# A change to a kernel

A Trainium2 kernel in raw Bass. Each change is traced through the code before it is run; then its result is given, and at the end why.

## The inputs

From the reference program:

~~~python
kernel_name = 'mk_decoder_postln_d1_seqx_r4_4f0264'
~~~

The reference program's inputs, by name, type and shape:

~~~text
x: float32 [1, 2048, 256]
ctx_1024: float32 [1, 1601, 256]
L0_attn_rotation_params: float32 [16, 16]
L0_attn_entangle_params: float32 [16, 16]
L0_xattn_Wq: float32 [256, 256]
L0_xattn_bq: float32 [256]
L0_xattn_Wk: float32 [256, 256]
L0_xattn_bk: float32 [256]
L0_xattn_Wv: float32 [256, 256]
L0_xattn_bv: float32 [256]
L0_xattn_Wo: float32 [256, 256]
L0_xattn_bo: float32 [256]
L0_ffn_weight_q: int8 [256, 256]
L0_ffn_weight_scale: float32 [256]
L0_ffn_bias: float32 [256]
~~~

## The kernel

This version passes the check below. Parts that the changes do not touch are left out, as marked.

~~~python
from contextlib import ExitStack
import math
import numpy as np
import concourse.bass as bass
from concourse import mybir
P = 128
F32 = mybir.dt.float32
BF16 = mybir.dt.bfloat16
I32 = mybir.dt.int32
ALU = mybir.AluOpType
ACT = mybir.ActivationFunctionType
AX = mybir.AxisListType
L, D, H, DH = 2048, 256, 16, 16
NT = L // P
LC = 1601
NCT = (LC + P - 1) // P
CT = D // P
ROWS = 6 * DH
KROWS = ROWS + 3
RING = 4
LOOPS = 3
UNITS = 16
AHEAD = 20
CHUNK = 512
NF = 9
EPS = 1e-5
TOPK = int(2 * math.log(L))
NEG = -3.0e38
ROUND = 1.5 * 2.0 ** 23
C1, S1, R2 = math.cos(math.pi / 8), math.sin(math.pi / 8), math.sqrt(0.5)
K_PARTS = [(0, 3, 0), (48, 2, 0), (80, 1, 0)]
Q_PARTS = [(0, 1, 0), (16, 1, 0), (32, 1, 0), (48, 1, 1), (64, 1, 1), (80, 1, 2)]
LOADS = len(K_PARTS) + len(Q_PARTS)
def tables():
    f1 = np.arange(NF)
    a, b = np.arange(P), np.arange(P)
    ang = 2 * np.pi * ((a[:, None, None] * (f1[None, :, None] + 16 * b[None, None, :])) % L) / L
    c, s = np.cos(ang), np.sin(ang)
    t1 = np.stack([c, s, -s], axis=2)
    t2 = np.stack([c.transpose(2, 1, 0), s.transpose(2, 1, 0)], axis=2)
    wt = np.where((f1 == 0) | (f1 == 8), 1.0, 2.0)
    ang16 = 2 * np.pi * ((f1[:, None] * np.arange(16)[None, :]) % 16) / 16
    w16 = np.stack([np.cos(ang16), -np.sin(ang16)], 1) * wt[:, None, None] / (L * D)
    e16 = np.stack([np.cos(ang16), np.sin(ang16)], 1) * wt[:, None, None] / L
    sgn = np.where(a < 64, 1.0, -1.0)
    sel = np.zeros((P, 68))
# ... lines 47 to 56 left out
def decoder_layer(nc, A, out):
    ctx = ExitStack()
    base = (nc.sbuf_base + 31) // 32 * 32
    KB = 1024
    names = [0]
    def sb(off, shape, dt=F32):
        names[0] += 1
        return nc.alloc_sbuf_tensor_at(f"t{names[0]}", shape, dt, offset=base + off)
    O_X, O_Y, O_KV, O_KQ = 0, 16 * KB, 32 * KB, 64 * KB
    O_SP, O_P, O_OSB, O_V = 88 * KB, 120 * KB, 136 * KB, 140 * KB
    O_T1, O_T2, O_FR, O_S = 146 * KB, 160 * KB, 170 * KB, 186 * KB
    class Region:
        def __init__(self, at, end):
            self.at, self.end = at, end
        def __call__(self, shape, dt=F32):
            size = int(np.prod(shape[1:])) * {F32: 4, BF16: 2, I32: 4}[dt]
            t = sb(self.at, shape, dt)
            self.at += (size + 31) // 32 * 32
            assert base + self.at <= base + self.end, (self.at, self.end)
            return t
# ... lines 77 to 88 left out
    o_ring = [O_KQ, O_KQ + 8 * KB, O_KQ + 16 * KB, O_Y]
    k_ring = [sb(o, [P, L], BF16) for o in o_ring]
    q_ring = [sb(o + 4 * KB, [P, L], BF16) for o in o_ring]
    probs = [sb(O_P + 2 * KB * n, [P, CHUNK]) for n in range(8)]
    o_sb = [sb(O_OSB + 2 * KB * n, [P, CHUNK]) for n in range(2)]
    v_ring = [sb(O_Y + 8 * KB + 2 * KB * b, [P, NT, 32]) for b in range(RING)]
    kv = sb(O_KV, [P, NT, 2 * D])
# ... lines 96 to 117 left out
    ones_row = small([1, P])
    mx, negm, mrest = small([P, 2, NT, 2]), small([P, NT]), small([P, NT])
    msplit, mT, recip = small([P, 8, NT], BF16), small([3 * NT, P], BF16), small([P, 2, 4, 4])
    csum, gvec, bb, extra = small([P, CT]), small([P, CT]), small([1, 1]), small([1, 1])
# ... lines 122 to 136 left out
    TILE_OF = [0, 8] + [t for n in range(1, 8) for t in (n, 16 - n)]
    GROUPS = 4
# ... lines 139 to 144 left out
    ps = ctx.enter_context(nc.psum_tensor("ps", [P, 8, CHUNK], F32))
    mx_ps = [ps[:, 0:2, :], ps[:, 2:4, :]]
    def ex_bank(c, wide):
        return ps[:, c - 2 if wide and c >= 2 else 4 + c % 2, :]
    o_ps = [ps[:, 6 + n, :] for n in range(2)]
    out_t = [ps[:, 6 + n, 0:NT * 17].rearrange("p (s c d) -> p s c d", s=4, d=17) for n in range(2)]
    mt_ps = [ps[:, 6 + n, 384:448].bitcast(BF16) for n in range(2)]
    ks = nc.dram_tensor("k_parts", [3, D, L], BF16, kind="Internal").ap()
    qs = nc.dram_tensor("q_parts", [3, D, L], BF16, kind="Internal").ap()
    sems = {}
    def S(name):
        if name not in sems:
            sems[name] = ctx.enter_context(nc.semaphore(name))
        return sems[name]
    HALF = L // 2
    PIECES = [(0, 0, slice(0, HALF)), (1, 0, slice(0, HALF)), (0, 0, slice(HALF, L)), (1, 0, slice(HALF, L)),
              (0, 1, slice(0, L)), (1, 1, slice(0, L))]
    CTX_BANKS = (4, 5, 7)
    kq_loaded = [S(f"kq_loaded{b}") for b in range(RING)]
    m_rows = [S(f"m_rows{b}") for b in range(RING)]
    parts_out = [S(f"parts_out{c}") for c in range(CT)]
    SLOT_R = {0: 0, 8: 1, 4: 2, 2: 4, 6: 5, 1: 8, 7: 9, 3: 10, 5: 11}
    SLOT_I = {4: 3, 2: 6, 6: 7, 1: 12, 7: 13, 3: 14, 5: 15}
    X_ORDER = [0, 8, 4, 1, 7, 3, 5, 2, 6]
    F_ORDER = [0, 8, 4, 2, 6, 1, 7, 3, 5]
    slot = [zs_a[:, n, :] for n in range(14)] + [zs_b[:, n, :] for n in range(16)]
    F1, F2, G1, G3, SA1, SA2, SB1, SB2 = slot[22:30]
    O = {4: c_big[:, 4, :], 1: y1[:, 4, :], 2: y1[:, 5, :], 3: y1[:, 6, :], 5: y1[:, 7, :], 6: y1[:, 8, :], 7: y1[:, 9, :]}
    SD = c_big[:, 5, :]
    block = ctx.enter_context(nc.Block())
    def load(sp, b, h):
        for r, n, m in K_PARTS:
            sp.dma_start(k_ring[b][r:r + DH * n, :], ks[m:m + n, bass.ds(h * DH, DH), :]).then_inc(kq_loaded[b], 16)
        for r, n, m in Q_PARTS:
            sp.dma_start(q_ring[b][r:r + DH * n, :], qs[m:m + n, bass.ds(h * DH, DH), :]).then_inc(kq_loaded[b], 16)
    def rows(sp, b, h):
        sp.wait_ge(S("mT_copied"), h + 1)
        sp.dma_start(q_ring[b][ROWS:KROWS, :].rearrange("p (t i) -> p t i", i=P), mT[:, :]).then_inc(m_rows[b], 16)
    @block.sync
    def _(sp):
# ... lines 185 to 191 left out
        for m in range(3):
            if m < 2:
                sp.wait_ge(S(f"part{m + 1}_ready"), 4)
            else:
                sp.wait_ge(S("part3_k"), 2)
            for r, n, first in K_PARTS:
                if first <= m < first + n:
                    sp.dma_start(k_ring[0][r + DH * m:r + DH * m + DH, :], parts[3 + m][0:DH, 0, :])\
                      .then_inc(S("first_loaded"), 16)
            if m == 2:
                sp.wait_ge(S("part3_q"), 2)
            for r, _, part in Q_PARTS:
                if part == m:
                    sp.dma_start(q_ring[0][r:r + DH, :], parts[m][0:DH, 0, :]).then_inc(S("first_loaded"), 16)
        def send_parts(c):
            for n in range(6):
                dst = ks if n >= 3 else qs
                sp.dma_start(dst[n % 3, c * P:(c + 1) * P, :], parts[n][:, c, :]).then_inc(parts_out[c], 16)
        send_parts(0)
# ... lines 211 to 229 left out
        sp.dma_start(tab_inv[:, :, :, :], A["tab_inv"]).then_inc(S("tabs_in"), 16)
        def step(it, hb, more_rows, more_loads):
            h = it * RING + hb
            if more_rows:
                rows(sp, (hb + 1) % RING, h + 1)
            if more_loads:
                sp.wait_ge(S("quads_done"), (h + 1) * UNITS + 2)
                load(sp, hb % RING, h + RING)
        with sp.Fori(0, LOOPS) as it:
            for hb in range(RING):
                step(it, hb, True, True)
        for hb in range(H - LOOPS * RING):
            h = LOOPS * RING + hb
            step(LOOPS, hb, h + 1 < H, h + RING < H)
        sp.wait_ge(S("corr_tiles"), 1)
        sp.dma_start(c_row[0:1, :].rearrange("p (t i) -> p t i", i=P), c_tiles[:, :]).then_inc(S("corr_sb"), 16)
# ... lines 246 to 249 left out
        for k in range(GROUPS):
# ... lines 251 to 254 left out
            while tiles:
                n = 2 if len(tiles) > 1 and tiles[1] == tiles[0] + 1 else 1
                r = slice(tiles[0], tiles[0] + n)
                sp.dma_start(o_v[:, r, :], x3[:, r, :]).then_inc(S("stored"), 16)
# ... lines 259 to 261 left out
    def _(pe):
        pe.sem_inc(S("quads_done"), 2)
        pe.wait_ge(S("weights_in"), 16)
        pe.wait_ge(S("cols_in"), 16)
        for e in range(CT):
            for half, (wl, wr) in enumerate(((wkT, wqT), (wvT, wo))):
                for c in range(CT):
                    pe.matmul(ps[:, e, half * D:(half + 1) * D], wl[:, c, e * P:(e + 1) * P], wr[:, c, :],
                              start=(c == 0), stop=(c == CT - 1))
        for half, (bl, wr) in enumerate(((bkc, wqT), (bvc, wo))):
            for c in range(CT):
                pe.matmul(ps[0:1, 2, half * D:(half + 1) * D], bl[:, c:c + 1], wr[:, c, :],
                          start=(c == 0), stop=(c == CT - 1))
        for e in range(CT):
            for c in range(CT):
                pe.matmul(ps[:, 3, e:e + 1], wkT[:, c, e * P:(e + 1) * P], bqc[:, c:c + 1],
                          start=(c == 0), stop=(c == CT - 1))
        for c in range(CT):
            last = pe.matmul(ps[0:1, 3, 4:5], bkc[:, c:c + 1], bqc[:, c:c + 1], start=(c == 0), stop=(c == CT - 1))
        last.then_inc(S("fold_ps"), 1)
        pe.wait_ge(S("ones_set"), 1)
        pe.wait_ge(S("fold_sb"), 3)
        pe.matmul(ps[:, 6, :], ones_row[0:1, :], bias_row[0:1, :], start=True, stop=True).then_inc(S("fold_ps"), 1)
        def context(n):
            t, half, c = n // 4, n // 2 % 2, n % 2
            if n == 0:
                pe.wait_ge(S("ctx_in"), 16)
            if n % 4 == 0 and t >= 3:
                pe.wait_ge(S("kv_sb"), t - 2)
            m = min(P, LC - t * P)
            last = pe.matmul(ps[0:m, CTX_BANKS[t % 3], half * D:(half + 1) * D], ctxT[:, c, t * P:t * P + m],
                             ab[:, c, half * D:(half + 1) * D], start=(c == 0), stop=(c == CT - 1))
            if n % 4 == 3:
                last.then_inc(S("kv_ps"), 1)
        def maxima(b, half, tile, use, n):
            if n == 0:
                pe.wait_ge(S("mx_free"), use + 1)
            k0 = half * 1024 + n * CHUNK
            ins = pe.matmul(mx_ps[half][:, n, :], q_ring[b][0:ROWS, tile * P:(tile + 1) * P],
                            k_ring[b][0:ROWS, k0:k0 + CHUNK], start=True, stop=True)
            if n == 1:
                ins.then_inc(S("mx_ready"), 1)
        def turn_maxima(h, bank):
            pe.wait_ge(S("split_ready"), h + 1)
            pe.transpose(mt_ps[bank], msplit[:, :, :].rearrange("p m t -> p (m t)"), identb[:, :])\
              .then_inc(S("mT_ready"), 1)
        def exponents(b, c, j, e, wide):
            if not wide or (j == 0 and c < 2):
                pe.wait_ge(S("probs_ready"), e + 1)
            elif j == 0:
                pe.wait_ge(S("mx_free"), 2 * H * UNITS + 2)
            else:
                pe.wait_ge(S("probs_ready"), e - 1)
            pe.matmul(ex_bank(c, wide), k_ring[b][0:KROWS, j * P:(j + 1) * P],
                      q_ring[b][0:KROWS, c * CHUNK:(c + 1) * CHUNK], start=True, stop=True).then_inc(S("scores_ready"), 1)
        def values(it, n):
            hb, j = n // UNITS, n % UNITS
            if j == 0:
                pe.wait_ge(S("mT_copied"), it * RING + hb + 1)
            pe.wait_ge(S("probs_ready"), (it * (RING * UNITS) + n) * 4 + 6)
            for c in range(4):
                last = pe.matmul(o_ps[hb % 2][32 * c:32 * c + 32, :], v_ring[hb % RING][:, j, :],
                                 probs[4 * (n % 2) + c][:, :], start=(j == 0), stop=(j == UNITS - 1))
            last.then_inc(S("quads_done"), 1)
        def turn_out(h, bank):
            pe.wait_ge(S("o_copied"), h + 1)
            for s in range(4):
                last = pe.matmul(out_t[bank][:, s, :, :], o_sb[bank][:, s * P:(s + 1) * P], sel[:, :],
                                 start=True, stop=True)
            last.then_inc(S("outt_ready"), 1)
        done = 0
        for use in range(2 * AHEAD):
            g, half = use // 2, use % 2
            if use == 0:
                pe.wait_ge(S("first_loaded"), 16 * 12)
                pe.wait_ge(S("fold_sb"), 5)
            if g == UNITS and half == 0:
                pe.wait_ge(kq_loaded[1], 16 * LOADS)
            maxima(g // UNITS, half, g % UNITS, use, 0)
            if use + 1 < 2 * AHEAD:
                maxima(g // UNITS, half, g % UNITS, use, 1)
            while done < 4 * NCT and done * (2 * UNITS) < (use + 1) * 4 * NCT:
                context(done)
                done += 1
            if use == 2 * UNITS + 1:
                pe.wait_ge(S("consts_in"), 32)
                pe.wait_ge(S("fold_sb"), 6)
                turn_maxima(0, 0)
        pe.wait_ge(S("kv_sb"), NCT)
        pe.wait_ge(S("v_set"), RING)
        pe.wait_ge(S("k_ones"), RING)
        def scores(it, n, c, wide=False):
            hb, j = n // UNITS, n % UNITS
            if j == 0 and c == 0:
                pe.wait_ge(m_rows[hb % RING], (it + hb // RING) * 16 + 16)
            exponents(hb % RING, c, j, it * (RING * UNITS * 4) + 4 * n + c, wide)
        def heads(it, count, last):
            for n in range(count * UNITS):
                hb, j = n // UNITS, n % UNITS
                h = it * RING + hb
                g = n + AHEAD
                more = not last or n + 1 < count * UNITS
                wide = last and n + 1 >= (count - 1) * UNITS
                ahead = not last or g < count * UNITS
                mb, tile, use = g // UNITS % RING, g % UNITS, (it * (RING * UNITS) + g) * 2
                if more:
                    scores(it, n + 1, 0, wide)
                if not last or g - 1 < count * UNITS:
                    maxima((g - 1) // UNITS % RING, 1, (g - 1) % UNITS, use - 1, 1)
                if more:
                    for c in range(1, 4 if wide else 2):
                        scores(it, n + 1, c, wide)
                if j == 0:
                    pe.wait_ge(S("v_ready"), h + 1)
                if j == 13 and (not last or hb + 1 < count):
                    pe.wait_ge(S("attn_ready"), h)
                    turn_maxima(h + 1, (hb + 1) % 2)
                values(it, n)
                if more and not wide:
                    scores(it, n + 1, 2)
                if ahead:
                    if tile == 0:
                        nth = it + g // UNITS // RING + (1 if mb else 0)
                        pe.wait_ge(kq_loaded[mb], nth * (16 * LOADS))
                    maxima(mb, 0, tile, use, 0)
                if more and not wide:
                    scores(it, n + 1, 3)
                if ahead:
                    maxima(mb, 0, tile, use, 1)
                    maxima(mb, 1, tile, use + 1, 0)
                if j == UNITS - 1:
                    turn_out(h, hb % 2)
        for c in range(4):
            scores(0, 0, c)
        with pe.Fori(0, LOOPS) as it:
            heads(it, RING, False)
        heads(LOOPS, H - LOOPS * RING, True)
        def forward(src, cols, f, re, im):
            yr = src[:, SLOT_R[f], cols]
            odd = f not in (0, 8)
            pe.matmul(re, tab_fwd[:, f, 0, :], yr, start=True, stop=not odd)
            if odd:
                pe.matmul(re, tab_fwd[:, f, 2, :], src[:, SLOT_I[f], cols], start=False, stop=True)
            last = pe.matmul(im, tab_fwd[:, f, 1, :], yr, start=True, stop=not odd)
            if odd:
                last = pe.matmul(im, tab_fwd[:, f, 0, :], src[:, SLOT_I[f], cols], start=False, stop=True)
            return last
        pe.wait_ge(S("tabs_in"), 32)
        pe.wait_ge(S("kvy_ready"), 1)
        pe.wait_ge(S("mx_free"), 2 * H * UNITS + 2)
        pe.wait_ge(S("csum_ready"), CT)
        for c in range(CT):
            last = pe.matmul(ps[0:1, 3, 0:1], csum[:, c:c + 1], gvec[:, c:c + 1], start=(c == 0), stop=(c == CT - 1))
        last.then_inc(S("fold_ps"), 1)
        for n, f in enumerate(X_ORDER):
            if n == 3:
                pe.wait_ge(S("fold_sb"), 7)
            if n >= 4:
                pe.wait_ge(S("kf_sb"), n - 3)
            forward(kvy, slice(0, D), f, ps[:, n % 4, 0:D], ps[:, n % 4, D:2 * D]).then_inc(S("kf_ps"), 1)
        pe.wait_ge(S("probs_ready"), H * 64 + 2)
        pe.wait_ge(S("attn_ready"), H)
        for n, f in enumerate(X_ORDER):
            if f == 0:
                pe.wait_ge(S("y1_even"), 1)
            elif f == 1:
                pe.wait_ge(S("y1_odd"), 1)
            elif f == 2:
                pe.wait_ge(S("y1_two"), 1)
            if n >= 4:
# ... lines 432 to 435 left out
        o = ps[:, 0, 0:18].rearrange("p (f m) -> p f m", m=2)
        pe.matmul(o, tab_inv[:, 0, 0, :], rj[:, :, 0:2], start=True, stop=False)
        pe.matmul(o, tab_inv[:, 0, 1, :], rj[:, :, 2:4], start=False, stop=True).then_inc(S("u_ps"), 1)
        pe.wait_ge(S("u_sb"), 1)
        pe.transpose(ps[0:18, 1, 0:P], u_sb[:, :], ident[:, :]).then_inc(S("u_ps"), 1)
        pe.wait_ge(S("u_sb"), 2)
        pe.matmul(ps[0:16, 2, 0:P], w16[:, :], uT[:, :], start=True, stop=True).then_inc(S("corr_ps"), 1)
        for n, f in enumerate(F_ORDER):
            b = 3 + n % 4
# ... lines 445 to 447 left out
        pe.wait_ge(S("wrec_ready"), 1)
        pe.matmul(ps[:, 7, 0:1], ones_row[0:1, :], wrec[0:1, :], start=True, stop=True).then_inc(S("wrec_ps"), 1)
        pe.wait_ge(S("w_turned"), 16)
        pe.matmul(ps[:, 0, 0:18], w_tiles[:, :], e16[:, :], start=True, stop=True).then_inc(S("h_ps"), 1)
        pe.wait_ge(S("h_sb"), 4)
        o = ps[:, 1, 0:18].rearrange("p (f m) -> p f m", m=2)
        pe.matmul(o, tab_fwd[:, 0, 0, :], hh[:, :, 0:2], start=True, stop=False)
        pe.matmul(o, tab_fwd[:, 0, 1, :], hh[:, :, 2:4], start=False, stop=True).then_inc(S("h_ps"), 1)
        pe.wait_ge(S("vf_sb"), 2 * NF)
        for n, f in enumerate(F_ORDER):
            pe.wait_ge(S("g_ready"), 2 * (n + 1))
            if n >= 6:
                pe.wait_ge(S("z_sb"), n - 5)
            w = D if f in (0, 8) else 2 * D
            o = ps[:, 2 + n % 6, 0:w]
            if f in (0, 8):
                pe.matmul(o, gtab[:, f, 0, :], spec[:, f, 2, :], start=True, stop=False)
                last = pe.matmul(o, gtab[:, f, 1, :], spec[:, f, 3, :], start=False, stop=True)
            else:
                pe.matmul(o, gtab[:, f, 0, :], spec[:, f, 2:4, :].rearrange("p a c -> p (a c)"), start=True, stop=False)
                last = pe.matmul(o, gtab[:, f, 1, :], spec[:, f, 3:5, :].rearrange("p a c -> p (a c)"),
                                 start=False, stop=True)
            last.then_inc(S("z_ps"), 1)
        pe.wait_ge(S("wffn_ready"), 1)
# ... lines 472 to 490 left out
    def _(act):
# ... lines 492 to 494 left out
        def part(m, n):
            kq, c, r = PIECES[n]
            if m == 0:
                act.wait_ge(S("full_ready"), n + 1)
            elif n < 4:
                act.wait_ge(S("rest_ready"), n + 1)
            else:
                act.wait_ge(S("rest_late"), n - 3)
            act.activation(parts[3 * kq + m][:, c, r], full[kq][:, r], ACT.Copy).then_inc(S(f"part{m + 1}_ready"), 1)
# ... lines 504 to 516 left out
        for t in range(NCT):
# ... lines 518 to 524 left out
                        act.wait_ge(S("csum_ready"), c)
                    act.activation(sum_junk[:, :], ctxT[:, c, :], ACT.Copy, accum_out=csum[:, c:c + 1])\
                       .then_inc(S("csum_ready"), 1)
            n = min(P, LC - t * P)
            act.wait_ge(S("kv_ps"), t + 1)
            if t == NCT - 1:
                act.wait_ge(S("kv_zero"), 1)
            act.activation(kv[0:n, t, :], ps[0:n, CTX_BANKS[t % 3], :], ACT.Copy).then_inc(S("kv_sb"), 1)
        def copy_turned(h, bank, sent):
            act.wait_ge(S("mT_ready"), h + 1)
            if sent:
                act.wait_ge(*sent)
            act.activation(mT[:, :], mt_ps[bank][0:3 * NT, :], ACT.Copy).then_inc(S("mT_copied"), 1)
        copy_turned(0, 0, None)
        act.wait_ge(parts_out[1], 96)
        def exps(it, n, r, wide=False):
            e = it * (RING * UNITS * 4) + 4 * n + r
            if r == 0:
                act.wait_ge(S("quads_done"), it * (RING * UNITS) + n + 1)
            act.wait_ge(S("scores_ready"), e + 1)
            act.activation(probs[4 * (n % 2) + r][:, :], ex_bank(r, wide), ACT.Exp).then_inc(S("probs_ready"), 1)
        def copy_out(h, bank):
            act.wait_ge(S("quads_done"), (h + 1) * UNITS + 2)
            act.activation(o_sb[bank][:, :], o_ps[bank], ACT.Copy).then_inc(S("o_copied"), 1)
        def heads(it, count, last):
            for n in range(count * UNITS):
                hb, j = n // UNITS, n % UNITS
                h = it * RING + hb
                more = not last or n + 1 < count * UNITS
                wide = last and n + 1 >= (count - 1) * UNITS
                if more:
                    exps(it, n + 1, 0, wide)
                if j == 13 and (not last or hb + 1 < count):
                    copy_turned(h + 1, (hb + 1) % 2, (m_rows[hb % RING], (it + hb // RING) * 16 + 16))
                if more:
                    exps(it, n + 1, 1, wide)
                if j == UNITS - 1:
                    copy_out(h, hb % 2)
                if more:
                    exps(it, n + 1, 2, wide)
                    exps(it, n + 1, 3, wide)
        for r in range(4):
            exps(0, 0, r)
        with act.Fori(0, LOOPS) as it:
            heads(it, RING, False)
        heads(LOOPS, H - LOOPS * RING, True)
        act.wait_ge(S("fold_ps"), 3)
        act.activation(extra[0:1, :], ps[0:1, 3, 0:1], ACT.Copy).then_inc(S("fold_sb"), 1)
        for n, f in enumerate(X_ORDER):
            act.wait_ge(S("kf_ps"), n + 1)
            act.activation(spec[:, f, 0:2, :], ps[:, n % 4, :].rearrange("p (a c) -> p a c", a=2), ACT.Copy)\
               .then_inc(S("kf_sb"), 1)
            if 1 <= n <= 4:
                g = n - 1
                act.wait_ge(S("nbias_ready"), g + 1)
                for t in (8 + 2 * g, 9 + 2 * g):
                    act.activation(x1[:, t, :], y_sb[:, t, :], ACT.Identity, bias=nbias[:, t:t + 1],
                                   scale=rstd[:, t:t + 1]).then_inc(S("x1_act"), 1)
        act.wait_ge(S("u_ps"), 2)
        act.activation(uT[:, :], ps[0:18, 1, 0:P], ACT.Copy).then_inc(S("u_sb"), 1)
        act.wait_ge(S("corr_ps"), 1)
        act.activation(c_tiles[:, :], ps[0:16, 2, 0:P], ACT.Copy).then_inc(S("corr_tiles"), 1)
        for n, f in enumerate(F_ORDER):
            act.wait_ge(S("vf_ps"), n + 1)
            b = 3 + n % 4
            act.activation(spec[:, f, 2:4, :], ps[:, b, :].rearrange("p (a c) -> p a c", a=2), ACT.Copy)\
               .then_inc(S("vf_sb"), 1)
            act.activation(spec[:, f, 4, :], ps[:, b, 0:D], ACT.Copy, scale=-1.0).then_inc(S("vf_sb"), 1)
            if n == 3:
                act.wait_ge(S("nmax_ready"), 1)
                act.wait_ge(S("corr_sb"), 16)
                act.activation(e_row[0:1, :], c_row[0:1, :], ACT.Exp, bias=nmax[0:1, :]).then_inc(S("e_ready"), 1)
        act.wait_ge(S("hf_sb"), 2)
        for n, f in enumerate(F_ORDER):
# ... lines 599 to 602 left out
        def norm2(k):
            act.wait_ge(S("nbias2_ready"), k + 1)
            for n in range(4 * k, 4 * k + 4):
                act.activation(x2[:, n, :], x2[:, n, :], ACT.Identity, bias=nbias[:, n:n + 1],
                               scale=rstd[:, n:n + 1]).then_inc(S("x2_ready"), 1)
# ... lines 608 to 627 left out
    def _(pool):
        chain = [0]
        def link(ins):
            chain[0] += 1
            ins.then_inc(S("pool_chain"), 1)
            pool.wait_ge(S("pool_chain"), chain[0])
        def tt(o, a, b, op):
            return pool.tensor_tensor(o, a, b, op)
        def scaled(o, a, by):
            return pool.tensor_scalar(o, a, by, None, ALU.mult)
        pool.memset(ones_row[:, :], 1.0).then_inc(S("ones_set"), 1)
        pool.memset(kv[:, NCT - 1:NT, :], 0.0).then_inc(S("kv_zero"), 1)
# ... lines 640 to 643 left out
        pool.wait_ge(S("part3_q"), 2)
        link(pool.memset(k_ring[2][ROWS:KROWS, :], 1.0))
        pool.sem_inc(S("k_ones"), 1)
        pool.wait_ge(S("full_ready"), 6)
# ... lines 648 to 661 left out
        def take_values(h):
            if h >= RING:
                pool.wait_ge(S("quads_done"), (h - RING + 1) * UNITS + 2)
            pool.tensor_copy(v_ring[h % RING][:, :, 0:DH], x_sb[:, :, h * DH:(h + 1) * DH]).then_inc(S("v_ready"), 1)
        def residual(h):
            pool.wait_ge(S("attn_ready"), h + 1)
            tt(y_sb[:, :, h * DH:(h + 1) * DH], attn[h % RING][:, :, :], x_sb[:, :, h * DH:(h + 1) * DH], ALU.add)\
                .then_inc(S("attn_used"), 1)
        def even_side(x, y, s):
            link(tt(s[:, 0:4, :], y[:, 0:4, :], y[:, 4:8, :], ALU.add))
            link(tt(s[:, 4:8, :], y[:, 0:4, :], y[:, 4:8, :], ALU.subtract))
            link(tt(s[:, 8:10, :], s[:, 0:2, :], s[:, 2:4, :], ALU.add))
            link(tt(y[:, 2:4, :], s[:, 0:2, :], s[:, 2:4, :], ALU.subtract))
            link(tt(y[:, 0, :], s[:, 8, :], s[:, 9, :], ALU.add))
            link(tt(y[:, 1, :], s[:, 8, :], s[:, 9, :], ALU.subtract))
            link(tt(s[:, 8, :], s[:, 5, :], s[:, 7, :], ALU.subtract))
            link(tt(s[:, 9, :], s[:, 5, :], s[:, 7, :], ALU.add))
        def kv_dft():
# ... lines 680 to 699 left out
            for side, b0, p in ((0, 14, 0), (1, 15, 3)):
                link(scaled(s[:, 6, :], s[:, p + 1, :], R2))
                link(tt(s[:, 7, :], s[:, b0, :], s[:, 6, :], ALU.add))
                if side == 0:
                    link(tt(s[:, 8, :], s[:, b0, :], s[:, 6, :], ALU.subtract))
                else:
                    link(tt(s[:, 8, :], s[:, 6, :], s[:, b0, :], ALU.subtract))
                ca, cb = (C1, S1) if side == 0 else (S1, C1)
                link(scaled(s[:, 9, :], s[:, p, :], ca))
                link(scaled(s[:, 10, :], s[:, p + 2, :], cb))
# ... lines 710 to 716 left out
                if side == 0:
                    link(tt(y[:, o + 1, :], s[:, 7, :], s[:, 9, :], ALU.subtract))
                    link(tt(y[:, o + 3, :], s[:, 8, :], s[:, 10, :], ALU.subtract))
                else:
                    link(tt(y[:, o + 1, :], s[:, 9, :], s[:, 7, :], ALU.subtract))
                    link(tt(y[:, o + 3, :], s[:, 10, :], s[:, 8, :], ALU.subtract))
# ... lines 723 to 726 left out
        pool.wait_ge(S("v_ready"), RING)
        link(pool.memset(k_ring[3][ROWS:KROWS, :], 1.0))
        pool.sem_inc(S("k_ones"), 1)
        pool.wait_ge(S("kv_sb"), NCT)
        for t in range(NCT):
            n = min(P, LC - t * P)
            ins = tt(kv[0:n, t, :], kv[0:n, t, :], bias_b[0:n, :], ALU.add)
        link(ins)
        pool.sem_inc(S("attn_used"), RING)
        work = kv_dft()
        for h in range(H):
            next(work, None)
            residual(h)
            if h + RING < H:
# ... lines 741 to 743 left out
        def inverse_roots(lo, n, which, name):
            pool.wait_ge(S(name), which)
            link(pool.tensor_scalar(rstd[:, lo:lo + n], mv[:, lo:lo + n, 1], EPS, None, ALU.add))
            tt(rstd[:, lo:lo + n], rstd[:, lo:lo + n], expo[:, lo:lo + n], ALU.pow).then_inc(S(name + "_root"), 1)
        pairs = lambda a: a.rearrange("p (s t) -> p s t", s=2)
        for g in range(4):
            r = pairs(rstd[:, :])[:, :, 2 * g:2 * g + 2]
            pool.wait_ge(S("var1"), g + 1)
            v = mv[:, :, 1:2].rearrange("p (s t) m -> p s (t m)", s=2)[:, :, 2 * g:2 * g + 2]
            link(pool.tensor_scalar(r, v, EPS, None, ALU.add))
            tt(r, r, pairs(expo[:, :])[:, :, 2 * g:2 * g + 2], ALU.pow).then_inc(S("var1_root"), 1)
        pool.wait_ge(S("y1_sum"), 4)
# ... lines 756 to 768 left out
        Z = lambda f: z[:, f, 1, :]
# ... lines 770 to 784 left out
        def inverse_roots(k, name):
            g = slice(4 * k, 4 * k + 4)
            pool.wait_ge(S(name), k + 1)
            link(pool.tensor_scalar(rstd[:, g], mv[:, g, 1], EPS, None, ALU.add))
            tt(rstd[:, g], rstd[:, g], expo[:, g], ALU.pow).then_inc(S(name + "_root"), 1)
        inverse_roots(0, "var2")
        inverse_roots(1, "var2")
        def with_bias(k):
            g = slice(4 * k, 4 * k + 4)
            pool.wait_ge(S("x2_ready"), 4 * k + 4)
            tt(x2b[:, g, :], x2[:, g, :], fb_b[:, :].unsqueeze(1).broadcast_to([P, 4, D]), ALU.add)\
                .then_inc(S("x2b_ready"), 1)
        def add_x2(k):
            g = slice(4 * k, 4 * k + 4)
            pool.wait_ge(S("x2b_ready"), k + 1)
            pool.wait_ge(S("y3_made"), 4 * k + 4)
            tt(y3[:, g, :], y3[:, g, :], x2b[:, g, :], ALU.add).then_inc(S("y3_ready"), 1)
# ... lines 802 to 812 left out
    def _(dve):
        chain = [0]
        def link(ins):
            chain[0] += 1
            ins.then_inc(S("dve_chain"), 1)
            dve.wait_ge(S("dve_chain"), chain[0])
        dve.sem_inc(S("mx_free"), 2)
        dve.memset(msplit[:, 3:8, :], 0.0)
        for b in range(2):
            dve.memset(k_ring[b][ROWS:KROWS, :], 1.0).then_inc(S("k_ones"), 1)
        dve.wait_ge(S("cols_in"), 16)
        def full_piece(n):
            kq, c, r = PIECES[n]
            if kq:
                ins = dve.tensor_scalar(full[1][:, r], xT[:, c, r], entc[:, c:c + 1], None, ALU.mult)
            else:
                dve.wait_ge(S(f"xT_in{n // 2}"), 16)
                ins = dve.tensor_scalar(full[0][:, r], xT[:, c, r], rotc[:, c:c + 1], float(DH) ** -0.5, ALU.mult, ALU.mult)
            ins.then_inc(S("full_ready"), 1)
        for n in range(4):
            full_piece(n)
        for n in range(4):
            kq, _, r = PIECES[n]
            dve.wait_ge(S("part1_ready"), n + 1)
            dve.wait_ge(S("full_ready"), n + 1)
            dve.tensor_tensor(full[kq][:, r], full[kq][:, r], parts[3 * kq][:, 0, r], ALU.subtract)\
               .then_inc(S("rest_ready"), 1)
        for n in (1, 3):
            r = PIECES[n][2]
            dve.wait_ge(S("part2_ready"), n + 1)
            dve.wait_ge(S("rest_ready"), n + 1)
            dve.tensor_tensor(parts[5][:, 0, r], full[1][:, r], parts[4][:, 0, r], ALU.subtract).then_inc(S("part3_k"), 1)
        def reduce_max(half, g, use):
            dve.wait_ge(S("mx_ready"), use + 1)
            dve.tensor_reduce(mx[:, g // UNITS % 2, g % UNITS, half:half + 1], mx_ps[half], AX.XY, ALU.max).then_inc(S("mx_free"), 1)
        def split(h, parity, step, first=False):
            def then(ins, n):
                ins.then_inc(S("split_chain"), 1)
                dve.wait_ge(S("split_chain"), h * 4 + n)
            if step == 0:
                dve.wait_ge(S("mx_free"), (h + 1) * (2 * UNITS) + 2)
                dve.tensor_reduce(negm[:, :], mx[:, parity, :, :], AX.X, ALU.max, negate=True).then_inc(S("split_chain"), 1)
            elif step == 1:
                if not first:
                    dve.wait_ge(S("mT_ready"), h)
                dve.wait_ge(S("split_chain"), h * 4 + 1)
                then(dve.tensor_copy(msplit[:, 0, :], negm[:, :]), 2)
                dve.tensor_tensor(mrest[:, :], negm[:, :], msplit[:, 0, :], ALU.subtract).then_inc(S("split_chain"), 1)
            else:
                dve.wait_ge(S("split_chain"), h * 4 + 3)
                then(dve.tensor_copy(msplit[:, 1, :], mrest[:, :]), 4)
                dve.tensor_tensor(msplit[:, 2, :], mrest[:, :], msplit[:, 1, :], ALU.subtract)\
                   .then_inc(S("split_ready"), 1)
        def normalise(b, h, bank):
            dve.wait_ge(S("outt_ready"), h + 1)
            dve.reciprocal(recip[:, bank, :, :], out_t[bank][:, :, :, 16]).then_inc(S("recip_ready"), 1)
            dve.wait_ge(S("recip_ready"), h + 1)
            dve.wait_ge(S("attn_used"), h + 1)
            dve.tensor_tensor(attn[b][:, :, :].rearrange("p (c s) d -> p s c d", s=4), out_t[bank][:, :, :, 0:DH],
                              recip[:, bank, :, :].unsqueeze(3).broadcast_to([P, 4, 4, DH]), ALU.mult)\
               .then_inc(S("attn_ready"), 1)
        for g in range(AHEAD):
            if g == 3:
                dve.wait_ge(S("part3_k"), 2)
                dve.wait_ge(S("part3_q"), 2)
                full_piece(4)
                full_piece(5)
            for half in range(2):
                reduce_max(half, g, 2 * g + half)
                if g == UNITS:
                    split(0, 0, half + 1, True)
            if g == UNITS - 1:
                split(0, 0, 0)
        def heads(it, count, last):
            for n in range(count * UNITS):
                g = n + AHEAD
                h_max = it * RING + g // UNITS
                for half in range(2):
                    if not last or g < count * UNITS:
                        reduce_max(half, g, (it * (RING * UNITS) + g) * 2 + half)
                    if g % UNITS == 0 and (not last or g <= count * UNITS):
                        split(h_max - 1, None, half + 1)
                if g % UNITS == UNITS - 1 and (not last or g < count * UNITS):
                    split(h_max, g // UNITS % 2, 0)
                if n % UNITS == UNITS - 1:
                    hb = n // UNITS
                    normalise(hb % RING, it * RING + hb, hb % 2)
        with dve.Fori(0, LOOPS) as it:
            heads(it, RING, False)
        heads(LOOPS, H - LOOPS * RING, True)
        def moments(src, tiles, name):
            for t in tiles:
                last = dve.bn_stats(stats[:, t, :], src[:, t, :])
            link(last)
            for t in tiles:
                last = dve.bn_aggr(mv[:, t, :], stats[:, t, :])
            last.then_inc(S(name), 1)
        def norm(dst, src, t):
            return dve.tensor_scalar(dst[:, t, :], src[:, t, :], mv[:, t, 0:1], rstd[:, t:t + 1],
                                     ALU.subtract, ALU.mult)
        dve.wait_ge(S("attn_used"), H + RING)
        y, s = y1, scr1
        def ln1_moments(g):
            moments(y_sb, (2 * g, 2 * g + 1, 2 * g + 8, 2 * g + 9), "var1")
        def ln1_norm(g):
            dve.wait_ge(S("var1_root"), g + 1)
            dve.wait_ge(S("var1"), g + 1)
            r = slice(8 + 2 * g, 10 + 2 * g)
            dve.scalar_tensor_tensor(nbias[:, r], mv[:, r, 0], -1.0, rstd[:, r], ALU.mult, ALU.mult)\
               .then_inc(S("nbias_ready"), 1)
            norm(x1, y_sb, 2 * g)
            link(norm(x1, y_sb, 2 * g + 1))
        def ln1_sums(g):
            dve.wait_ge(S("x1_act"), 2 * g + 2)
            a, b = slice(2 * g, 2 * g + 2), slice(8 + 2 * g, 10 + 2 * g)
            dve.tensor_tensor(y[:, a, :], x1[:, a, :], x1[:, b, :], ALU.add).then_inc(S("y1_sum"), 1)
            dve.tensor_tensor(y[:, b, :], x1[:, a, :], x1[:, b, :], ALU.subtract).then_inc(S("y1_diff"), 1)
# ... lines 930 to 948 left out
        def stt(o, a, by, b, op):
            return dve.scalar_tensor_tensor(o, a, by, b, ALU.mult, op)
# ... lines 951 to 953 left out
        for side in range(2):
            b0, p = y[:, 8 + 4 * side, :], 10 + 3 * side
            ca, cb = (C1, S1) if side == 0 else (S1, C1)
            stt(v0, s[:, p + 1, :], R2, b0, ALU.add)
            if side == 0:
                stt(v1, s[:, p + 1, :], -R2, b0, ALU.add)
            else:
                stt(v1, s[:, p + 1, :], R2, b0, ALU.subtract)
            dve.tensor_scalar(g0, s[:, p + 2, :], cb, None, ALU.mult)
            link(dve.tensor_scalar(g1, s[:, p + 2, :], ca, None, ALU.mult))
            stt(v2, s[:, p, :], ca, g0, ALU.add)
            link(stt(v3, s[:, p, :], cb, g1, ALU.subtract))
# ... lines 966 to 970 left out
            if side == 0:
                dve.tensor_tensor(y[:, o + 1, :], v0, v2, ALU.subtract)
                last = dve.tensor_tensor(y[:, o + 3, :], v1, v3, ALU.subtract)
            else:
                dve.tensor_tensor(y[:, o + 1, :], v2, v0, ALU.subtract)
                last = dve.tensor_tensor(y[:, o + 3, :], v3, v1, ALU.subtract)
# ... lines 977 to 1002 left out
        dve.tensor_copy(rj[:, :, 0], ri[:, :, 0]).then_inc(S("rj_ready"), 1)
        dve.tensor_scalar(rj[:, :, 1], ri[:, :, 1], sign[:, 1:2], None, ALU.mult).then_inc(S("rj_ready"), 1)
        dve.tensor_scalar(rj[:, :, 2], ri[:, :, 1], sign[:, 0:1], None, ALU.mult).then_inc(S("rj_ready"), 1)
        dve.tensor_copy(rj[:, :, 3], ri[:, :, 0]).then_inc(S("rj_ready"), 1)
        dve.tensor_copy(wffn[:, :, :], wffn_words[:, :, 0:2 * D:2]).then_inc(S("wffn_ready"), 1)
# ... lines 1008 to 1015 left out
        dve.wait_ge(S("corr_sb"), 16)
        link(dve.max(top[:, 0:8], c_row[:, :]))
        dve.tensor_scalar(nmax[:, :], top[:, 0:1], -1.0, None, ALU.mult).then_inc(S("nmax_ready"), 1)
        link(dve.match_replace(c2_row[:, :], top[:, 0:8], c_row[:, :], NEG))
        link(dve.max(top[:, 8:16], c2_row[:, :]))
        link(dve.memset(top[:, TOPK:16], NEG))
        link(dve.match_replace(w_row[:, :], top[:, 8:16], c2_row[:, :], NEG))
# ... lines 1023 to 1039 left out
        dve.tensor_copy(hf[:, :, 0:2], hp2).then_inc(S("hf_sb"), 1)
        dve.tensor_scalar(hf[:, :, 2], hp2[:, :, 1], -1.0, None, ALU.mult).then_inc(S("hf_sb"), 1)
        dve.wait_ge(S("hf_sb"), 2)
        for n, f in enumerate(F_ORDER):
# ... lines 1044 to 1046 left out
        def take(n):
            f = F_ORDER[n]
            dve.wait_ge(S("z_ps"), n + 1)
            r, i = SLOT_R[f], SLOT_I.get(f)
            o = ps[:, 2 + n % 6, :]
            if i is None:
                ins = stt(z[:, f, 0, :], y1[:, r, :], 1.0 / 16, o[:, 0:D], ALU.add)
            else:
                ins = stt(z[:, f, :, :], y1[:, r:i + 1:i - r, :], 1.0 / 8, o.rearrange("p (a c) -> p a c", a=2), ALU.add)
            ins.then_inc(S("z_sb"), 1)
        C = lambda f: z[:, f, 0, :]
        tt = lambda o, a, b, op: dve.tensor_tensor(o, a, b, op)
        E = slot[0:9]
# ... lines 1060 to 1090 left out
        tt(V1, P1, Q1, ALU.add)
        dve.tensor_scalar(V2, Q2, S1, None, ALU.mult)
        link(dve.tensor_scalar(V3, Q2, C1, None, ALU.mult))
        stt(A1, P2, C1, V2, ALU.add)
        stt(A2, P2, S1, V3, ALU.subtract)
# ... lines 1096 to 1104 left out
        W1, W2, H1, H3 = (y1[:, n, :] for n in range(4))
        dve.tensor_scalar(W1, SB1, C1, None, ALU.mult)
        dve.tensor_scalar(W2, SB1, S1, None, ALU.mult)
        stt(O[2], SD, R2, F2, ALU.add)
        link(stt(O[6], SD, R2, F2, ALU.subtract))
# ... lines 1110 to 1115 left out
        def group_out(k):
            for n in range(2 * k, 2 * k + 2):
                if n == 0:
                    dve.tensor_copy(x2[:, 0, :], E[0])
                    last = dve.tensor_copy(x2[:, 1, :], E[8])
                else:
                    tt(x2[:, 2 * n, :], E[n], O[n], ALU.add)
                    last = tt(x2[:, 2 * n + 1, :], E[n], O[n], ALU.subtract)
            link(last)
            moments(x2, range(4 * k, 4 * k + 4), "var2")
        def negated_mean(k, name, done):
            g = slice(4 * k, 4 * k + 4)
            dve.wait_ge(S(name), k + 1)
            dve.wait_ge(S(name + "_root"), k + 1)
            dve.scalar_tensor_tensor(nbias[:, g], mv[:, g, 0], -1.0, rstd[:, g], ALU.mult, ALU.mult)\
               .then_inc(S(done), 1)
        group_out(0)
        group_out(1)
        def scale_out(k):
            dve.wait_ge(S("ffn_ps"), k + 1)
            for n in range(4):
                t = 4 * k + n
                dve.scalar_tensor_tensor(y3[:, t, :], ps[:, 4 + 2 * (k % 2) + n // 2, n % 2 * D:(n % 2 + 1) * D],
                                         xscale[:, t:t + 1], ws_b[:, :], ALU.mult, ALU.mult)\
                   .then_inc(S("y3_made"), 1)
        def moments3(k):
            dve.wait_ge(S("y3_ready"), k + 1)
            moments(y3, range(4 * k, 4 * k + 4), "var3")
        negated_mean(0, "var2", "nbias2_ready")
        for k in range(GROUPS):
# ... lines 1146 to 1148 left out
            dve.wait_ge(S("x2_ready"), 4 * k + 4)
            link(dve.tensor_reduce(amax[:, g], x2[:, g, :], AX.X, ALU.max, apply_absolute_value=True))
            link(dve.tensor_scalar(xscale[:, g], amax[:, g], 1e-6, 1.0 / 127.0, ALU.max, ALU.mult))
            dve.reciprocal(xinv[:, g], xscale[:, g]).then_inc(S("xinv_ready"), 1)
            if k >= 2:
# ... lines 1154 to 1159 left out
            if k:
                dve.wait_ge(S("xqb_ready"), k)
            dve.tensor_scalar(xqc[:, :, :], xq[:, :, :], ROUND - 128.0, ROUND + 127.0, ALU.max, ALU.min)\
               .then_inc(S("xqc_ready"), 1)
        scale_out(2)
# ... lines 1165 to 1178 left out
def kernel(**inputs):
# ... lines 1180 to 1182 left out
    def cols(v):
        return np.ascontiguousarray(v.reshape(CT, P).T)
    def rows_of(v):
        return np.ascontiguousarray(np.broadcast_to(v[None, :], (P, v.shape[0])))
    arrays = {
        "x": a["x"][0], "xT": a["x"][0].T, "ctxT": a["ctx_1024"][0].T,
# ... lines 1189 to 1197 left out
    handles = {k: nc.dram_tensor(k, v.shape, mybir.dt.from_np(v.dtype), kind="ExternalInput").ap()
               for k, v in arrays.items()}
    result = nc.dram_tensor("layer_out", [L, D], F32, kind="ExternalOutput").ap()
# ... lines 1201 to 1204 left out
~~~

## The check

Each version is built for the chip and then run in the instruction-level simulator with its race detector on. The run must end, and the outputs must be finite and agree with the reference within bounds. A version can fail by a data race, a semaphore race, a deadlock, NaN or inf, wrong values, a read of memory that it has not written, or a refusal by the build. The simulator fills memory that was never written with NaN and refuses most reads of bytes that still belong to an earlier tile.

## Change 1, to the kernel above

~~~diff
--- before.py
+++ after.py
@@ -293,14 +293,13 @@
                              ab[:, c, half * D:(half + 1) * D], start=(c == 0), stop=(c == CT - 1))
             if n % 4 == 3:
                 last.then_inc(S("kv_ps"), 1)
-        def maxima(b, half, tile, use, n):
-            if n == 0:
-                pe.wait_ge(S("mx_free"), use + 1)
-            k0 = half * 1024 + n * CHUNK
-            ins = pe.matmul(mx_ps[half][:, n, :], q_ring[b][0:ROWS, tile * P:(tile + 1) * P],
-                            k_ring[b][0:ROWS, k0:k0 + CHUNK], start=True, stop=True)
-            if n == 1:
-                ins.then_inc(S("mx_ready"), 1)
+        def maxima(b, half, tile, use):
+            pe.wait_ge(S("mx_free"), use + 1)
+            for n in range(2):
+                k0 = half * 1024 + n * CHUNK
+                last = pe.matmul(mx_ps[half][:, n, :], q_ring[b][0:ROWS, tile * P:(tile + 1) * P],
+                                 k_ring[b][0:ROWS, k0:k0 + CHUNK], start=True, stop=True)
+            last.then_inc(S("mx_ready"), 1)
         def turn_maxima(h, bank):
             pe.wait_ge(S("split_ready"), h + 1)
             pe.transpose(mt_ps[bank], msplit[:, :, :].rearrange("p m t -> p (m t)"), identb[:, :])\
@@ -337,9 +336,7 @@
                 pe.wait_ge(S("fold_sb"), 5)
             if g == UNITS and half == 0:
                 pe.wait_ge(kq_loaded[1], 16 * LOADS)
-            maxima(g // UNITS, half, g % UNITS, use, 0)
-            if use + 1 < 2 * AHEAD:
-                maxima(g // UNITS, half, g % UNITS, use, 1)
+            maxima(g // UNITS, half, g % UNITS, use)
             while done < 4 * NCT and done * (2 * UNITS) < (use + 1) * 4 * NCT:
                 context(done)
                 done += 1
@@ -362,33 +359,25 @@
                 g = n + AHEAD
                 more = not last or n + 1 < count * UNITS
                 wide = last and n + 1 >= (count - 1) * UNITS
-                ahead = not last or g < count * UNITS
-                mb, tile, use = g // UNITS % RING, g % UNITS, (it * (RING * UNITS) + g) * 2
                 if more:
-                    scores(it, n + 1, 0, wide)
-                if not last or g - 1 < count * UNITS:
-                    maxima((g - 1) // UNITS % RING, 1, (g - 1) % UNITS, use - 1, 1)
-                if more:
-                    for c in range(1, 4 if wide else 2):
+                    for c in range(4 if wide else 2):
                         scores(it, n + 1, c, wide)
                 if j == 0:
                     pe.wait_ge(S("v_ready"), h + 1)
+                values(it, n)
+                if more and not wide:
+                    scores(it, n + 1, 2)
+                    scores(it, n + 1, 3)
                 if j == 13 and (not last or hb + 1 < count):
                     pe.wait_ge(S("attn_ready"), h)
                     turn_maxima(h + 1, (hb + 1) % 2)
-                values(it, n)
-                if more and not wide:
-                    scores(it, n + 1, 2)
-                if ahead:
+                if not last or g < count * UNITS:
+                    mb, tile, use = g // UNITS % RING, g % UNITS, (it * (RING * UNITS) + g) * 2
                     if tile == 0:
                         nth = it + g // UNITS // RING + (1 if mb else 0)
                         pe.wait_ge(kq_loaded[mb], nth * (16 * LOADS))
-                    maxima(mb, 0, tile, use, 0)
-                if more and not wide:
-                    scores(it, n + 1, 3)
-                if ahead:
-                    maxima(mb, 0, tile, use, 1)
-                    maxima(mb, 1, tile, use + 1, 0)
+                    maxima(mb, 0, tile, use)
+                    maxima(mb, 1, tile, use + 1)
                 if j == UNITS - 1:
                     turn_out(h, hb % 2)
         for c in range(4):
@@ -554,8 +543,6 @@
                 wide = last and n + 1 >= (count - 1) * UNITS
                 if more:
                     exps(it, n + 1, 0, wide)
-                if j == 13 and (not last or hb + 1 < count):
-                    copy_turned(h + 1, (hb + 1) % 2, (m_rows[hb % RING], (it + hb // RING) * 16 + 16))
                 if more:
                     exps(it, n + 1, 1, wide)
                 if j == UNITS - 1:
@@ -563,6 +550,8 @@
                 if more:
                     exps(it, n + 1, 2, wide)
                     exps(it, n + 1, 3, wide)
+                if j == 13 and (not last or hb + 1 < count):
+                    copy_turned(h + 1, (hb + 1) % 2, (m_rows[hb % RING], (it + hb // RING) * 16 + 16))
         for r in range(4):
             exps(0, 0, r)
         with act.Fori(0, LOOPS) as it:
@@ -851,11 +840,9 @@
                 dve.wait_ge(S("split_chain"), h * 4 + n)
             if step == 0:
                 dve.wait_ge(S("mx_free"), (h + 1) * (2 * UNITS) + 2)
-                dve.tensor_reduce(negm[:, :], mx[:, parity, :, :], AX.X, ALU.max, negate=True).then_inc(S("split_chain"), 1)
-            elif step == 1:
+                then(dve.tensor_reduce(negm[:, :], mx[:, parity, :, :], AX.X, ALU.max, negate=True), 1)
                 if not first:
                     dve.wait_ge(S("mT_ready"), h)
-                dve.wait_ge(S("split_chain"), h * 4 + 1)
                 then(dve.tensor_copy(msplit[:, 0, :], negm[:, :]), 2)
                 dve.tensor_tensor(mrest[:, :], negm[:, :], msplit[:, 0, :], ALU.subtract).then_inc(S("split_chain"), 1)
             else:
@@ -879,10 +866,10 @@
                 full_piece(5)
             for half in range(2):
                 reduce_max(half, g, 2 * g + half)
-                if g == UNITS:
-                    split(0, 0, half + 1, True)
+                if g == UNITS and half == 0:
+                    split(0, 0, 1, True)
             if g == UNITS - 1:
-                split(0, 0, 0)
+                split(0, 0, 0, True)
         def heads(it, count, last):
             for n in range(count * UNITS):
                 g = n + AHEAD
@@ -890,8 +877,8 @@
                 for half in range(2):
                     if not last or g < count * UNITS:
                         reduce_max(half, g, (it * (RING * UNITS) + g) * 2 + half)
-                    if g % UNITS == 0 and (not last or g <= count * UNITS):
-                        split(h_max - 1, None, half + 1)
+                    if half == 0 and g % UNITS == 0 and (not last or g <= count * UNITS):
+                        split(h_max - 1, None, 1)
                 if g % UNITS == UNITS - 1 and (not last or g < count * UNITS):
                     split(h_max, g // UNITS % 2, 0)
                 if n % UNITS == UNITS - 1:
~~~

### Trace

1. Hunks, in order.
- `maxima` loses its argument `n`. It waits `mx_free` once, issues both 512-column matmuls into `mx_ps[half]` (banks 0-1 or 2-3), and increments `mx_ready` on the second.
- The preamble calls `maxima` once per use. Use 39 is now completed there, where its second matmul used to be deferred.
- PE `heads` drops the deferred matmul. Its order becomes scores 0,1 (0..3 when wide), values, scores 2,3, turn_maxima at j==13, maxima half 0, maxima half 1, turn_out.
- ACT `heads` moves `copy_turned` from after exps 0 to after exps 3 at j==13.
- DVE `split` merges steps 0 and 1 into step 0. The old step 2 becomes step 1.
- The DVE preamble and loop calls change to steps 0 and 1, the latter after half 0 only.

2. Call arity. Every printed call of `maxima` now passes four arguments: `maxima(g // UNITS, half, g % UNITS, use)`, `maxima(mb, 0, tile, use)`, `maxima(mb, 1, tile, use + 1)`. `mb, tile, use` are assigned inside the guarded block and read only there. The local `last` in `maxima` does not touch the parameter of `heads`.

3. mx counts. DVE gives 2 at the start through `dve.sem_inc(S("mx_free"), 2)`. Use u waits u+1, so reductions 0..u-2 are done, and u-2 is the last reader of the same half. Use 0 waits 1 and use 39 waits 40, which needs reductions 0..37. Loop n=0 has g=20, use 40, wait 41, which needs reduction 38. The preamble DVE loop does `reduce_max(half, g, 2 * g + half)` for 0..39, and mx_ready reaches 40 without the PE loop. Both matmuls follow the wait, so banks 0-3 never see PE and DVE together. Last trip: it=3, count 4, g<64, so n=43 gives use (192+63)*2 = 510 and 511. The total mx_free is 512+2, which matches `2 * H * UNITS + 2`.

4. Can removing the `g - 1` deferred matmul leave a tile half computed? Formerly n=1 of half 1 came one trip later. Now each call does both. The final guard `g < count * UNITS` covers g=63, and no earlier g is skipped. Every column of `mx_ps` is written before the increment on `last`. The Trainium skill's TensorE page says matmuls start and complete in program order, so the one increment covers both.

5. Scores and values order. `probs_ready` is awaited later at `H * 64 + 2`, which fits 1024 exponentials plus 2 credits. The increment of those credits lies in unprinted lines that the change does not touch. values(n) waits 4n+6, so exps 0..4n+3, all four chunks of n, are done. scores(n+1,2) has e=4n+6 and waits 4n+7, so exps up to 4n+4 are done. That is chunk 0 of n+1, the last reader of bank 4. scores(n+1,3) waits 4n+8, so chunk 1 of bank 5 is done. ACT's exps(n+1,0) waits quads_done n+1, which with 2 credits means values n-1. It does not need values(n), and values(n) waits for exps up to 4n+3, which ACT issues before it, so placing values before scores 2 closes no cycle.

6. Does j==13 deadlock, now that ACT does all four exps before `copy_turned`? PE at j=13 issues scores 0 and 1, values, scores 2 and 3, and only then `pe.wait_ge(S("attn_ready"), h)` and the transpose. ACT's exps 3 needs scores 3, which stands before the transpose. `copy_turned` needs mT_ready h+2, which is the transpose. PE then needs nothing from `copy_turned` until values j==0 of head h+1 and scores at j=15, through m_rows. At j=14 PE and ACT proceed: PE's scores 0 need at most exps already issued before copy_turned. Both orders run the same way round.

7. attn_ready h comes from normalise(h-1) in DVE trip 16h-1, after its reductions for g=16h+19. Those need the maxima in PE trip 16h-1, issued before `turn_out`. `turn_out` needs o_copied. ACT's copy_out stands after exps 1 and waits for values(n), issued earlier in the trip. PE's scores 2 and 3 before turn_out need exps 0 and 1 only, which precede copy_out. The maxima at j=0 of head h need the reductions done before normalise in that DVE trip. No ring forms.

8. split_ready. turn_maxima(h+1) at j=13 waits h+2. DVE issues split(h+1) step 1 at g=16(h+2), that is n=16h+12, after reduce half 0. Its matmuls are in PE trip j=12, before j=13. Example h=0: n=12, g=32, use 64, then the transpose at n=13. Last: n=44, g=64 is allowed by `g <= count * UNITS`. No reduction runs there, but `half == 0` still calls split(15), and turn_maxima(15) is at n=45.

9. The merged step 0 waits `mT_ready` >= h at n%16==11. For h=1 at n=11 that is the preamble transpose after use 33. Its split_ready 1 comes from DVE g=16 after use 32, whose mx_ready PE posted before use 33. For h=2 at n=27 it is the transpose at PE n=13. For h=15 at n=43 of it=3 it is turn_maxima(14) at n=29. PE reaches each without DVE's later reductions: at trip 13, maxima need reductions of g-1 at most, and the transpose needs the split done at trip 12 and, before it, `attn_ready` h (step 7). With h=0 `first` is true, so no wait is emitted.

10. split_chain values. Each head adds four: the reduction gives 4h+1, the copy 4h+2, the subtract 4h+3, and the second copy 4h+4 in step 1. The waits are h*4+1, +2, +3 and +4 in the same sequence, none skipped. The VectorE page warns that a same-engine read after write needs a semaphore. negm is read after the wait for +1, msplit 0 after +2, mrest after +3, msplit 1 after +4.

11. Write-after-read. negm is overwritten by the next head's reduction, and its last reader was awaited at +3. mrest's last reader posts split_ready, which precedes the transpose, which precedes mT_ready h. msplit 0 is written after that same wait, and msplit 1 later still. mx parity alternates per head. The reduction reads it after `mx_free` (h+1)*32+2, and the next writer of that parity is head h+2.

12. PSUM banks 6 and 7. turn_maxima(h+1) writes bank 6+(h+1)%2 while values(h) accumulate in the other bank, so clearing written-bits does not hurt them. The bank's old contents are out_t of head h-1, read by normalise(h-1) before attn_ready h. ACT reads the transposed columns before mT_copied h+2, which values j==0 of head h+1 waits for. turn_out(h) goes to bank 6+h%2.

13. mT and rows. The later `copy_turned` keeps `m_rows[hb % RING]` at (it+hb//4)*16+16, so the row DMA of head h has landed before mT is rewritten. SP's rows(h+1) waits mT_copied h+2, and scores for head h+1 at j=15 wait m_rows.

14. The wide part. n=47 issues scores of 48. c 0,1 wait e+1, and c 2,3 wait mx_free 514 before writing banks 0 and 1. Maxima ended at n=43. Later wide scores wait e-1, freeing the same bank one quad back. The kq wait at tile==0 keeps its threshold: g=32 in it=0 has mb=2, nth=1.

15. Weighing up: the changes reorder work without altering a count, and the merged split is stalled only by transposes that PE has already passed. The riskiest new access is the early write of msplit 0 at trip 11, closed by `dve.wait_ge(S("mT_ready"), h)`. The riskiest wait is ACT's late `copy_turned`, closed by the exps that scores 3 needs standing ahead of it. The forecast is that the version passes.

Verdict before the run: it passes the check (chance of passing: 95 in 100).

### Result

The version passed the check.

## Why change 1 passed

A near version deadlocked:

~~~text
DeadlockException: Deadlock detected!
simulate(): machine quiescent with 11 timeline(s) still parked — deadlock:
  Core 0: PE waits for ACT, ACT waits for PE.
  The program has branches, so an instruction said to be still to come may never run.
  Core 0: PE is stuck at I-1218 (Matmult, kernel.py:314): probs_ready (Sem148) is 59 and must be >= 60. ACT I-4733 (Activation, kernel.py:534) adds 1 on each pass of its loop, and ACT is stuck in that loop at I-8977; 507 more instructions would add to it.
[cut]
~~~

From that version to this one:

~~~diff
--- before.py
+++ after.py
@@ -544,6 +544,4 @@
                 if more:
                     exps(it, n + 1, 0, wide)
-                if j == 13 and (not last or hb + 1 < count):
-                    copy_turned(h + 1, (hb + 1) % 2, (m_rows[hb % RING], (it + hb // RING) * 16 + 16))
                 if more:
                     exps(it, n + 1, 1, wide)
@@ -553,4 +551,6 @@
                     exps(it, n + 1, 2, wide)
                     exps(it, n + 1, 3, wide)
+                if j == 13 and (not last or hb + 1 < count):
+                    copy_turned(h + 1, (hb + 1) % 2, (m_rows[hb % RING], (it + hb // RING) * 16 + 16))
         for r in range(4):
             exps(0, 0, r)
~~~

The tightest place is trip 13. PE now issues `scores(it, n + 1, 3)` before `turn_maxima`, and `copy_turned` waits `mT_ready`, which only that transpose raises. What keeps this safe is that `copy_turned` stands after `exps(it, n + 1, 3, wide)`.

The near version keeps the same PE order but has `copy_turned` between exps 0 and exps 1. In its first head, trip n=13, exps(14,0) is e=56. Exponentials 0 to 56 are 57 increments, and with 2 credits `probs_ready` is 59, as the message prints. scores(14,3) is e=59 and waits 60, that is exponential 57, exps(14,1). ACT is likely held at `act.wait_ge(S("mT_ready"), h + 1)`, asking for 2, whose transpose PE issues after scores 3. The message names PE waiting for ACT and ACT for PE, but not ACT's semaphore.

In this version exps 1 needs only scores 1, so score 3 is released, the transpose is issued and `copy_turned` follows. The original kernel had the early copy too, but its `turn_maxima` preceded `values` and scores 2 and 3. The rule comes from the code: each queue runs in order, and no wait may precede the instruction its supplier needs.

The merged split is safe because its `mT_ready` wait at n%16==11 asks for a transpose that PE reaches without the reductions behind that wait.

The trace in hindsight. Step 6 decided it: it placed scores 3 before the transpose and all four exps before `copy_turned`, the order whose reverse deadlocks. One number is false, in step 5: "exps(n+1,0) waits quads_done n+1". `exps` receives n+1 and adds 1, so it waits n+2. With 2 credits that is n values done, the last being values n-1, so the step's conclusion stands. Steps 3, 8, 9, 10 and 14 recount correctly. Step 5 took the 2 `probs_ready` credits from left-out lines; the printed 59 agrees with 57 exponentials plus 2. The pass settles the doubts about the merged split's early wait and the wide scores in the simulator; the chip is not run.

To carry over. When a producer's instruction and the consumer that waits for it are moved within two in-order queues, list what each queue must supply before reaching its wait, with real semaphore values for the one trip where both occur.
